# A change to a kernel

A Trainium2 kernel in raw Bass. Each change is traced through the code before it is run; then its result is given, and at the end why.

## The inputs

From the reference program:

~~~python
kernel_name = 'mk_flamingo_gated_d4_seqx_r8_4c2d30'
~~~

The reference program's inputs, by name, type and shape:

~~~text
x: float32 [16, 56, 256]
ctx_512: float32 [16, 1500, 64]
g_xattn: float32 [4]
g_ffn: float32 [4]
L0_xattn_Wq: float32 [256, 256]
L0_xattn_Wkv_expand: float32 [512, 64]
L0_xattn_Wout: float32 [256, 256]
L0_ffn_router_weight: float32 [64, 256]
L0_ffn_router_bias: float32 [64]
L0_ffn_expert_bias: float32 [64, 256]
L1_xattn_Wq: float32 [2048, 256]
L1_xattn_w_kc_q: float32 [16, 128, 192]
L1_xattn_w_kc_kv: float32 [16, 128, 64]
L1_xattn_W_qr: float32 [16, 192, 64]
L1_xattn_W_kr: float32 [16, 64, 64]
L1_xattn_Wo: float32 [256, 2048]
L1_ffn_w_gate: float32 [1024, 256]
L1_ffn_w_up: float32 [1024, 256]
L1_ffn_w_down: float32 [256, 1024]
L2_xattn_Wq: float32 [2048, 256]
L2_xattn_w_kc_q: float32 [16, 128, 192]
L2_xattn_w_kc_kv: float32 [16, 128, 64]
L2_xattn_W_qr: float32 [16, 192, 64]
L2_xattn_W_kr: float32 [16, 64, 64]
L2_xattn_Wo: float32 [256, 2048]
L2_ffn_SU_ug: float32 [256]
L2_ffn_SU_dp: float32 [1024]
L2_ffn_Wscale_ug: float32 [2048]
L2_ffn_Wscale_dp: float32 [256]
L2_ffn_W_up: float32 [1024, 256]
L2_ffn_W_gate: float32 [1024, 256]
L2_ffn_W_down: float32 [256, 1024]
L3_xattn_Wq: float32 [256, 256]
L3_xattn_Wkv_expand: float32 [512, 64]
L3_xattn_Wout: float32 [256, 256]
L3_ffn_router_w: float32 [8, 256]
L3_ffn_w_gate_up: float32 [8, 256, 1024]
L3_ffn_w_down: float32 [8, 512, 256]
L3_ffn_shared_gate_up: float32 [256, 1024]
L3_ffn_shared_down: float32 [512, 256]
~~~

## The kernel

This version passes the check below. Parts that the changes do not touch are left out, as marked.

~~~python
from contextlib import ExitStack
import numpy as np
import concourse.bass as bass
from concourse import mybir
F32 = mybir.dt.float32
F32R = mybir.dt.float32r
BF16 = mybir.dt.bfloat16
ACT = mybir.ActivationFunctionType
ALU = mybir.AluOpType
X = mybir.AxisListType.X
B, S, C = 16, 56, 256
T = B * S
TP = 2 * S
NT = T // TP
HALF = T // 2
CC = C // 128
LK, DC = 1500, 64
NH = 16
HP = NH // 2
HD = C // NH
SK = 64
KT, KP = 12, 125
DQ = 192
# ... lines 24 to 26 left out
SLOT_TILES = (T - NE) // 128 + NE
# ... lines 28 to 31 left out
def constants():
    def tables(length, dim):
# ... lines 34 to 36 left out
    def hadamard(n):
        h = np.ones((1, 1), np.float32)
        while h.shape[0] < n:
            h = np.block([[h, h], [h, -h]])
        return np.ascontiguousarray(h, np.float32)
# ... lines 42 to 47 stand in the diff
    turned = np.where(i < DQ // 2, 1, -1).astype(np.float32) * sin[:, (i + DQ // 2) % DQ]
    c["rope_q"] = np.ascontiguousarray(
        np.stack([cos[:, i], turned])[:, :, :3 * 128].reshape(2, S, 3, 128).transpose(3, 0, 2, 1)).astype(np.float32)
# ... lines 51 to 60 left out
        self.eng, self.sem, self.n = eng, sem, 0
# ... lines 62 to 65 left out
class Alloc:
    def __init__(self, nc, ctx, stage):
        self.nc, self.ctx, self.stage = nc, ctx, stage
    def sb(self, name, shape, dt=F32):
        return self.ctx.enter_context(self.nc.sbuf_tensor(f"{self.stage}_{name}", shape, dt))
    def ps(self, name, shape, dt=F32):
        return self.ctx.enter_context(self.nc.psum_tensor(f"{self.stage}_{name}", shape, dt))
    def sem(self, name):
        s = self.nc.alloc_semaphore(f"{self.stage}_{name}")
        USED.append(s)
        return s
# ... lines 77 to 81 left out
class Norm:
    def __init__(self, nc, a, g, turned=None):
# ... lines 84 to 89 left out
        self.turned = turned or a.ps("ln_turned", [128, 2, 512])
# ... lines 91 to 96 left out
        self.xnT_ready = a.sem("ln_xnT_ready")
    def vector(self, dve):
# ... lines 99 to 105 left out
        dve.reciprocal(self.rstd[:, :], self.std[:, :]).then_inc(self.scale_ready, 1)
# ... lines 107 to 113 left out
    def scalar(self, act):
        g = self.g
        act.wait_ge(self.mv_ready, NT)
        act.activation(self.std[:, :], self.mv[:, :, 1], ACT.Sqrt, bias=g.eps[0:TP, 0:1]).then_inc(self.std_ready, 1)
        for t in range(NT):
            act.wait_ge(self.turned_ready, t + 1)
            act.copy(g.xnT[:, :, t * TP:(t + 1) * TP],
                     self.turned[:, t % 2, 0:2 * TP].rearrange("p (c n) -> p c n", c=CC)).then_inc(self.xnT_ready, 1)
# ... lines 122 to 134 left out
        came = a.sem("came")
# ... lines 136 to 140 left out
            def _(sp):
                sp.dma_start(g.x[:, :, :], d["x"].rearrange("(t p) c -> p t c", p=TP)).then_inc(came, 16)
                sp.dma_start(g.ident[:, :], d["ident"]).then_inc(came, 16)
                sp.dma_start(raw[:, 0:4], d["g_xattn"].partition_broadcast(128)).then_inc(came, 16)
                sp.dma_start(raw[:, 4:8], d["g_ffn"].partition_broadcast(128)).then_inc(came, 16)
            @block.vector
            def _(dve):
                dve.memset(g.eps[:, :], EPS).then_inc(set_, 1)
            @block.scalar
            def _(act):
                act.wait_ge(came, 64)
                act.activation(g.gates[:, :], raw[:, :], ACT.Tanh).then_inc(done, 1)
# ... lines 153 to 158 left out
            def _(sp):
                sp.dma_start(out.rearrange("(t p) c -> p t c", p=TP), g.x[:, :, :]).then_inc(stored, 16)
                sp.wait_ge(stored, 16)
def causal_attention(nc, g, d, layer, magnitudes=None, ahead=None):
    gate = g.gates[0:TP, layer:layer + 1]
    NP = B // 2
    with ExitStack() as ctx:
        a = Alloc(nc, ctx, f"xattn{layer}")
        wq = a.sb("wq", [128, CC, C])
# ... lines 168 to 185 left out
        norm = Norm(nc, a, g)
# ... lines 187 to 189 left out
        ps_y = a.ps("ps_y", [128, 512])
        came = a.sem("came")
        zeroed = a.sem("zeroed")
        prod = a.sem("prod")
        taken = a.sem("taken")
        keys_ready = a.sem("keys_ready")
        scores_done = a.sem("scores_done")
# ... lines 197 to 200 left out
        turned = a.sem("turned")
# ... lines 202 to 208 left out
        with nc.Block() as block:
# ... lines 210 to 348 left out
            def _(dve):
# ... lines 350 to 367 left out
                def normalise(p):
# ... lines 369 to 375 left out
                def add(p):
# ... lines 377 to 387 left out
def top8_ffn(nc, g, d):
    E = 64
    gate = g.gates[0:TP, 4:5]
    with ExitStack() as ctx:
# ... lines 392 to 403 left out
        norm = Norm(nc, a, g)
        ps_l = a.ps("ps_l", [128, 512])
        ps_t = a.ps("ps_t", [128, 2, 512])
        ps_y = a.ps("ps_y", [128, 2, 512])
        came = a.sem("came")
# ... lines 409 to 412 left out
        turned = a.sem("turned")
# ... lines 414 to 417 left out
        with nc.Block() as block:
            @block.sync
            def _(sp):
                sp.dma_start(rw[:, :, :], d["L0_rw"].rearrange("(c p) n -> p c n", p=128)).then_inc(came, 16)
                sp.dma_start(bias[:, :], d["L0_rb"].partition_broadcast(TP)).then_inc(came, 16)
                sp.dma_start(eb[:, :], d["L0_eb"]).then_inc(came, 16)
            @block.tensor
            def _(pe):
                norm.tensor(pe)
                pe.wait_ge(came, 48)
                for t in range(NT):
                    pe.wait_ge(norm.xnT_ready, t + 1)
# ... lines 430 to 434 left out
                for t in range(NT):
                    if t >= 2:
                        pe.wait_ge(wT_ready, t - 1)
                    pe.transpose(ps_t[0:E, t % 2, 0:TP], e[:, t, :], g.ident[0:TP, 0:TP]).then_inc(turned, 1)
# ... lines 439 to 441 left out
                    pe.matmul(ps_y[0:TP, t % 2, 0:C], wT[:, t, :], eb[:, :], start=True, stop=True).then_inc(y_done, 1)
            @block.scalar
            def _(act):
                norm.scalar(act)
                act.wait_ge(shifted, 1)
                act.activation(e[:, :, :], e[:, :, :], ACT.Exp).then_inc(exp_done, 1)
                for t in range(NT):
                    act.wait_ge(turned, t + 1)
                    act.copy(wT[:, t, :], ps_t[0:E, t % 2, 0:TP]).then_inc(wT_ready, 1)
            @block.vector
            def _(dve):
# ... lines 453 to 460 left out
                dve.tensor_tensor(e[:, :, :], e[:, :, :], wide(mx[:, :]), ALU.subtract).then_inc(shifted, 1)
# ... lines 462 to 471 left out
                for t in range(NT):
# ... lines 473 to 477 left out
                    step(dve.scalar_tensor_tensor(out=g.x[:, t, :], in0=y[:, t, :], scalar=gate, in1=g.x[:, t, :],
                                                  op0=ALU.mult, op1=ALU.add))
# ... lines 480 to 487 stand in the diff
            pe.wait_ge(f["taken"], j - 1)
        for e in range(2):
            last = pe.matmul(f["ps"][64 * e:64 * e + 64, j % 2, 0:C], wkv[:, 2 * j + e, :], wo[:, 2 * j + e, :],
                             start=True, stop=True)
        last.then_inc(f["folded"], 1)
def out_weights_scalar(act, f, fold):
    for j in range(HP):
        act.wait_ge(f["folded"], j + 1)
        act.copy(fold[:, j, :], f["ps"][:, j % 2, 0:C]).then_inc(f["taken"], 1)
def queries_plain(nc, g, d, q, fold):
    IC = DQ // 2
    with ExitStack() as ctx:
# ... lines 500 to 560 stand in the diff
                    for h in range(2):
                        if n >= 2:
# ... lines 563 to 565 left out
                                             start=(c == 0), stop=(c == CC - 1))
                        last.then_inc(q_done, 1)
# ... lines 568 to 584 stand in the diff
                    act.copy(q[:, j, h * HALF:(h + 1) * HALF], ps_q[:, n % 2, 0:HALF]).then_inc(q_taken, 1)
            @block.vector
            def _(dve):
                norm.vector(dve)
def queries_roped(nc, g, d, q, fold):
    with ExitStack() as ctx:
# ... lines 591 to 598 stand in the diff
        G = a.sb("G", [128, CC, NH * DQ])
# ... lines 600 to 616 stand in the diff
                sp.dma_start(wkv[:, :, :], d["L2_wkv"].rearrange("k (h n) -> k h n", h=NH)).then_inc(came_o, 16)
# ... lines 618 to 648 stand in the diff
                        pe.wait_ge(u_ready, 2 * n - 2)
                    for c in range(CC):
                        at = (3 * j + t) * 128
# ... lines 652 to 663 left out
                for n in range(6 * HP + 1):
                    if n < 6 * HP:
                        wide(n)
                    if n >= 1:
# ... lines 668 to 694 stand in the diff
                        dve.wait_ge(u_used, n - 1)
                    for v in range(2):
# ... lines 697 to 699 left out
                                          ALU.mult).then_inc(u_ready, 1)
def latent_attention(nc, g, d, layer, q):
# ... lines 702 to 708 stand in the diff
        raw = [a.sb(f"raw{u}", [KP, KT, DC]) for u in range(2)]
# ... lines 710 to 716 stand in the diff
        qB = [a.sb(f"qB{u}", [128, G8], F32R) for u in range(2)]
        w = [a.sb(f"w{u}", [KP, G8]) for u in range(2)]
        mx = a.sb("mx", [128, 2, QTL])
        osb = a.sb("osb", [128, G8])
        rec = a.sb("rec", [64, G8])
        psW = a.ps("psW", [128, 3, 512])
# ... lines 723 to 732 stand in the diff
            body(0, 0)
            body(1, 1)
            with eng.Fori(1, B // 2 - 1) as i:
                body(2 * i, 0)
                body(2 * i + 1, 1)
            body(B - 2, 0)
            body(B - 1, 1)
        with nc.Block() as block:
# ... lines 741 to 761 stand in the diff
                    for lo, hi in ((0, 32), (32, 0)):
                        last = pool.tensor_tensor(turned_half[:, :, lo:lo + 32], raw[u][:, :, hi:hi + 32],
                                                  rope[:, 1, :, lo:lo + 32], ALU.mult)
# ... lines 765 to 781 stand in the diff
                        pe.wait_ge(max_ready, b * QTL + j)
                    for m in range(3):
# ... lines 784 to 786 left out
                def turn_maxima(b, u):
                    pe.wait_ge(max_ready, b * QTL + QTL)
# ... lines 789 to 792 left out
                def scores(b, u, t):
                    if t == 0:
                        pe.wait_ge(row_ready, b + 1)
                        pe.wait_ge(kB_ready, b + 1)
                        pe.wait_ge(qB_ready, b + 1)
                    wait_from(pe, exp_done, b * KT + t)
                    at = slice(t * KP, (t + 1) * KP)
# ... lines 800 to 802 left out
                    last.then_inc(scores_done, 1)
                def attend(b, u, t):
# ... lines 805 to 810 stand in the diff
                                         start=(t == 0), stop=(t == KT - 1))
                    if t == KT - 1:
                        last.then_inc(av_done, 1)
                def batch(b, u):
                    ahead = not (isinstance(b, int) and b == B - 1)
                    for t in range(KT):
                        scores(b, u, t)
                        if t >= 1:
# ... lines 819 to 831 stand in the diff
                each_batch(pe, batch)
# ... lines 833 to 858 stand in the diff
                    act.activation(w[t % 2][:, :].rearrange("p (h n) -> p h n", h=2), psS[0:KP, :, 0:GH],
                                   ACT.Exp).then_inc(exp_done, 1)
                def batch(b, u):
                    ahead = not (isinstance(b, int) and b == B - 1)
                    for t in range(KT):
# ... lines 864 to 898 stand in the diff
                        hi = qA[u][e * 64:e * 64 + 64, :].rearrange("p (j e s) -> p j e s", e=2, s=S)[:, :, e, :]
# ... lines 900 to 951 stand in the diff
        a = Alloc(nc, ctx, f"out{layer}")
        ps = a.ps("ps", [128, 2, 512])
        y_done, x_done = a.sem("y_done"), a.sem("x_done")
        with nc.Block() as block:
            @block.tensor
            def _(pe):
                for t in range(NT):
                    if t >= 2:
                        pe.wait_ge(x_done, t - 1)
                    for j in range(HP):
                        last = pe.matmul(ps[0:TP, t % 2, 0:C], q[:, j, t * TP:(t + 1) * TP], fold[:, j, :],
                                         start=(j == 0), stop=(j == HP - 1))
                    last.then_inc(y_done, 1)
            @block.vector
            def _(dve):
                for t in range(NT):
                    dve.wait_ge(y_done, t + 1)
                    dve.scalar_tensor_tensor(out=g.x[:, t, :], in0=ps[0:TP, t % 2, 0:C], scalar=gate, in1=g.x[:, t, :],
                                             op0=ALU.mult, op1=ALU.add).then_inc(x_done, 1)
# ... lines 971 to 978 left out
def butterflies(eng, step, v, w):
    src, dst = v, w
    for h in (4, 2, 1):
        pick = lambda t, k: t.rearrange("p (a u h) n -> p u a h n", u=2, h=h)[:, k, :, :, :]
# ... lines 983 to 985 left out
        src, dst = dst, src
    return src
def ternary_ffn(nc, g, d):
    gate = g.gates[0:TP, 5:6]
    NF = FF // 128
    with ExitStack() as ctx:
# ... lines 992 to 1016 left out
        ps_y = a.ps("ps_y", [128, 2, 512])
        norm = Norm(nc, a, g, ps_t)
        came, came_w = a.sem("came"), a.sem("came_w")
# ... lines 1020 to 1024 left out
        with nc.Block() as block:
            @block.sync
            def _(sp):
                sp.dma_start(wf[:, 0, :].rearrange("p (c n) -> p c n", c=CC), d["L1_gate"].rearrange("(c p) n -> p c n", p=128)).then_inc(came_w, 16)
                sp.dma_start(wf[:, 1, :].rearrange("p (c n) -> p c n", c=CC), d["L1_up"].rearrange("(c p) n -> p c n", p=128)).then_inc(came_w, 16)
                sp.dma_start(wf[:, 2, :].rearrange("p (c n) -> p c n", c=NF), d["L1_down"].rearrange("(c p) n -> p c n", p=128)).then_inc(came_w, 16)
                sp.dma_start(had256[:, :, :], d["had256"].rearrange("(c p) n -> p c n", p=128)).then_inc(came, 16)
                sp.dma_start(had128[:, :], d["had128"]).then_inc(came, 16)
                sp.dma_start(part[:, :], d["lanes"]).then_inc(came, 16)
            @block.gpsimd
            def _(pool):
                pool.memset(onesm[:, :], 1.0).then_inc(ready, 1)
                pool.tensor_copy(identb[:, :], g.ident[:, :]).then_inc(ready, 1)
# ... lines 1038 to 1131 left out
            def _(dve):
# ... lines 1133 to 1172 left out
                def quantise(t):
                    at = slice(t, t + 1)
# ... lines 1175 to 1184 left out
                def add(t):
# ... lines 1186 to 1216 left out
        ps_g = a.ps("ps_g", [128, 2, 512])
        ps_d = a.ps("ps_d", [128, 2, 512])
        norm = Norm(nc, a, g)
        came = a.sem("came")
# ... lines 1221 to 1225 left out
            def _(sp):
                chunks = lambda v: v.rearrange("(c p) n -> p c n", p=128)
                for dst, src in ((wd[:, :, :], chunks(d["L2_down"])), (had128[:, :], d["had128"]), (had256[:, :, :], chunks(d["had256"])),
                                 (su_ug[:, :], d["L2_su_ug"]), (su_dp[:, :], d["L2_su_dp"]), (sc_ug[:, :], d["L2_sc_ug"]),
                                 (sc_dp[:, :], d["L2_sc_dp"].partition_broadcast(128)),
                                 (wu[:, :, :], chunks(d["L2_up"])), (wg[:, :, :], chunks(d["L2_gate"]))):
                    sp.dma_start(dst, src).then_inc(came, 16)
            @block.gpsimd
            def _(pool):
                pool.wait_ge(came, 144)
                got = butterflies(pool, Chain(pool, pool_chain), wd[:, :, :], wd2[:, :, :])
                pool.memset(s[:, :, :], 0.0).then_inc(wd_ready, 1)
# ... lines 1238 to 1319 left out
def experts_ffn(nc, g, d):
    F4 = F3 // 128
    gate = g.gates[0:TP, 7:8]
    with ExitStack() as ctx:
# ... lines 1324 to 1326 left out
        before = a.sb("before", [TP, TP])
        numbers = a.sb("numbers", [1, SLOT_TILES])
        ones = a.sb("ones", [TP, TP])
# ... lines 1330 to 1332 left out
        first = a.sb("first", [TP, NT])
# ... lines 1334 to 1347 left out
        rows = a.sb("rows", [128, SLOT_TILES, C])
# ... lines 1349 to 1351 left out
        norm = Norm(nc, a, g)
        ps_d = a.ps("ps_d", [128, 2, 512])
        ps_u = a.ps("ps_u", [128, 2, 512])
        ps_g = a.ps("ps_g", [128, 2, 512])
# ... lines 1356 to 1359 left out
            a.sem(n) for n in ("came", "shared_came", "wdn_came", "cleared", "zero_stored", "l_done", "top_ready", "sg_ready",
                               "xs_ready", "own_ready", "places_done", "slots_ready", "scattered", "first_came", "rest_came",
                               "g_done", "u_done", "s_ready", "h_ready", "turned", "xT_ready", "gate_done", "up_done", "silu_done",
                               "inner_ready", "inner_turned", "innerT_ready", "down_done", "y_ready", "y_stored", "o_done", "x_done", "dve_chain"))
# ... lines 1364 to 1368 left out
        with nc.Block() as block:
# ... lines 1370 to 1521 left out
            def _(dve):
# ... lines 1523 to 1585 left out
                for t in range(NT):
                    dve.wait_ge(o_done, t + 1)
                    dve.scalar_tensor_tensor(out=g.x[:, t, :], in0=ps_d[0:TP, t % 2, 0:C], scalar=gate, in1=g.x[:, t, :],
                                             op0=ALU.mult, op1=ALU.add).then_inc(x_done, 1)
                for t in range(NT):
                    dve.wait_ge(gathered[t], 16)
                    dve.wait_ge(x_done, t + 1)
                    dve.scalar_tensor_tensor(out=g.x[:, t, :], in0=g.xn[:, t, :], scalar=gate, in1=g.x[:, t, :],
                                             op0=ALU.mult, op1=ALU.add).then_inc(x_done, 1)
# ... lines 1595 to 1603 left out
        g.ident = a.sb("ident", [128, 128])
# ... lines 1605 to 1623 left out
def layouts(i):
    f = lambda v: np.ascontiguousarray(v)
    r = {"x": f(i["x"].reshape(T, C)), "g_xattn": f(i["g_xattn"].reshape(1, 4)), "g_ffn": f(i["g_ffn"].reshape(1, 4))}
    first = i["ctx_512"][:, :SK].transpose(2, 0, 1)
    r["ctx_first"] = f(np.stack([first, first], 2).reshape(DC, B * 2 * SK))
    for n in (0, 3):
        r[f"L{n}_wq"] = f(i[f"L{n}_xattn_Wq"].T)
        r[f"L{n}_kv"] = f(i[f"L{n}_xattn_Wkv_expand"].T)
        r[f"L{n}_wo"] = f(i[f"L{n}_xattn_Wout"].T)
# ... lines 1633 to 1638 stand in the diff
        r[f"L{n}_wq"] = f(w["Wq"].reshape(NH, HK, C).transpose(1, 0, 2).reshape(HK, NH * C))
        r[f"L{n}_wkrT"] = f(w["W_kr"].transpose(2, 0, 1).reshape(64, NH * DC))
        r[f"L{n}_wkv"] = f(w["w_kc_kv"].transpose(1, 0, 2).reshape(HK, NH * DC))
        r[f"L{n}_wo"] = f(w["Wo"].reshape(C, NH, HK).transpose(2, 1, 0).reshape(HK, NH * C))
        wqrT = w["W_qr"].transpose(2, 0, 1)
# ... lines 1644 to 1646 left out
        else:
            half = DQ // 2
            turned = np.concatenate([wqrT[:, :, half:], wqrT[:, :, :half]], 2)
# ... lines 1650 to 1673 left out
~~~

## The check

Each version is built for the chip and then run in the instruction-level simulator with its race detector on. The run must end, and the outputs must be finite and agree with the reference within bounds. A version can fail by a data race, a semaphore race, a deadlock, NaN or inf, wrong values, a read of memory that it has not written, or a refusal by the build. The simulator fills memory that was never written with NaN and refuses most reads of bytes that still belong to an earlier tile.

## Change 1, to the kernel above

~~~diff
--- before.py
+++ after.py
@@ -42,6 +42,8 @@
     c = {"ident": np.eye(128, dtype=np.float32), "had256": hadamard(256), "had128": hadamard(128)}
     cos, sin = tables(LK, DC)
     signed = np.concatenate([-sin[:, :DC // 2], sin[:, DC // 2:]], 1)
+    c["rope_kT"] = np.ascontiguousarray(
+        np.concatenate([cos.T, signed.T]).reshape(2 * DC, KP, KT).transpose(0, 2, 1).reshape(2 * DC, LK))
     c["rope_k"] = np.stack([cos, signed]).reshape(2, KP, KT * DC)
     cos, sin = tables(S, DQ)
     i = np.arange(QT * 128) % DQ
@@ -480,8 +482,8 @@
 def wait_from(eng, sem, value):
     if not (isinstance(value, int) and value <= 0):
         eng.wait_ge(sem, value)
-def latent_outputs(a):
-    return dict(ps=a.ps("ps_fold", [128, 2, 512]), folded=a.sem("folded"), taken=a.sem("folded_taken"))
+def latent_outputs(a, norm):
+    return dict(ps=norm.turned, folded=a.sem("folded"), taken=a.sem("folded_taken"))
 def out_weights_tensor(pe, f, wkv, wo):
     for j in range(HP):
         if j >= 2:
@@ -500,61 +502,80 @@
         a = Alloc(nc, ctx, "q1")
         wq = a.sb("wq", [128, NH, C])
         wcqT = a.sb("wcqT", [IC, 2, NH, HK])
-        wqrT = a.sb("wqrT", [64, NH, DQ])
-        wkrT = a.sb("wkrT", [64, NH, DC])
+        wqrT = a.sb("wqrT", [128, HP, DQ])
+        wkrT = a.sb("wkrT", [128, HP, 2, DC])
         wkv = a.sb("wkv", [128, NH, DC])
         wo = a.sb("wo", [128, NH, C])
         z = a.sb("z", [IC, 2, 2, 2, DC])
-        y = a.sb("y", [128, 2, 2, DC])
+        y = a.sb("y", [128, 2, 2, 2, DC])
         aw = a.sb("a", [128, HP, CC, 2, DC])
         norm = Norm(nc, a, g)
-        f = latent_outputs(a)
-        ps_z = a.ps("ps_z", [128, 512])
-        ps_y = a.ps("ps_y", [128, 512])
+        f = latent_outputs(a, norm)
+        ps_z = a.ps("ps_z", [128, 2, 512])
+        ps_y = a.ps("ps_y", [128, 2, 512])
         ps_q = a.ps("ps_q", [128, 2, 512])
-        came, came_o = a.sem("came"), a.sem("came_o")
+        zeroed, came_r, came, came_o = a.sem("zeroed"), a.sem("came_r"), a.sem("came"), a.sem("came_o")
         z_done, z_ready, y_done, y_ready, a_done, a_ready, q_done, q_taken = (
             a.sem(n) for n in ("z_done", "z_ready", "y_done", "y_ready", "a_done", "a_ready", "q_done", "q_taken"))
         with nc.Block() as block:
             @block.sync
             def _(sp):
-                sp.dma_start(wqrT[:, :, :], d["L1_wqrT"].rearrange("r (h i) -> r h i", h=NH)).then_inc(came, 16)
-                sp.dma_start(wkrT[:, :, :], d["L1_wkrT"].rearrange("r (h e) -> r h e", h=NH)).then_inc(came, 16)
+                for e in range(2):
+                    sp.dma_start(wqrT[64 * e:64 * e + 64, :, :],
+                                 d["L1_wqrT"].rearrange("r (j e i) -> r j e i", j=HP, e=2)[:, :, e, :]).then_inc(came_r, 16)
+                sp.wait_ge(zeroed, 1)
+                for e in range(2):
+                    sp.dma_start(wkrT[64 * e:64 * e + 64, :, e, :],
+                                 d["L1_wkrT"].rearrange("r (j e n) -> r j e n", j=HP, e=2)[:, :, e, :]).then_inc(came_r, 16)
                 sp.dma_start(wcqT[:, :, :, :], d["L1_wcqT"].rearrange("i (u h k) -> i u h k", u=2, h=NH)).then_inc(came, 16)
                 sp.dma_start(wq[:, :, :], d["L1_wq"].rearrange("k (h n) -> k h n", h=NH)).then_inc(came, 16)
                 sp.dma_start(wkv[:, :, :], d["L1_wkv"].rearrange("k (h n) -> k h n", h=NH)).then_inc(came_o, 16)
                 sp.dma_start(wo[:, :, :], d["L1_wo"].rearrange("k (h n) -> k h n", h=NH)).then_inc(came_o, 16)
+            @block.gpsimd
+            def _(pool):
+                pool.memset(wkrT[:, :, :, :], 0.0).then_inc(zeroed, 1)
             @block.tensor
             def _(pe):
-                pe.wait_ge(came, 64)
-                for j in range(HP):
-                    if j >= 1:
-                        pe.wait_ge(z_ready, j)
+                norm.tensor(pe)
+                def fold_z(j):
+                    if j >= 2:
+                        pe.wait_ge(z_ready, j - 1)
+                    for u in range(2):
+                        last = pe.matmul(ps_z[0:IC, j % 2, u * 128:(u + 1) * 128], wqrT[:, j, u * IC:(u + 1) * IC],
+                                         wkrT[:, j, :, :], start=True, stop=True)
+                    last.then_inc(z_done, 1)
+                def fold_y(j):
+                    pe.wait_ge(z_ready, j + 1)
+                    if j >= 2:
+                        pe.wait_ge(y_ready, j - 1)
                     for e in range(2):
                         for u in range(2):
-                            at = (2 * e + u) * DC
-                            last = pe.matmul(ps_z[0:IC, at:at + DC], wqrT[:, 2 * j + e, u * IC:(u + 1) * IC],
-                                             wkrT[:, 2 * j + e, :], start=True, stop=True)
-                    last.then_inc(z_done, 1)
-                    pe.wait_ge(z_ready, j + 1)
-                    if j >= 1:
-                        pe.wait_ge(a_ready, j)
-                    for e in range(2):
-                        for u in range(2):
-                            last = pe.matmul(ps_y[:, e * DC:(e + 1) * DC], wcqT[:, u, 2 * j + e, :], z[:, j % 2, e, u, :],
+                            last = pe.matmul(ps_y[:, j % 2, e * 128:(e + 1) * 128], wcqT[:, u, 2 * j + e, :], z[:, j % 2, u, :, :],
                                              start=(u == 0), stop=(u == 1))
                     last.then_inc(y_done, 1)
+                def fold_a(j):
                     pe.wait_ge(y_ready, j + 1)
+                    if j >= 2:
+                        pe.wait_ge(a_ready, j - 1)
                     for c in range(CC):
                         for e in range(2):
-                            at = 128 + (2 * c + e) * DC
-                            last = pe.matmul(ps_y[:, at:at + DC], wq[:, 2 * j + e, c * 128:(c + 1) * 128],
-                                             y[:, j % 2, e, :], start=True, stop=True)
+                            at = (2 * c + e) * 128
+                            last = pe.matmul(ps_q[:, j % 2, at:at + 128], wq[:, 2 * j + e, c * 128:(c + 1) * 128],
+                                             y[:, j % 2, e, :, :], start=True, stop=True)
                     last.then_inc(a_done, 1)
+                pe.wait_ge(came_r, 64)
+                for n in range(HP + 2):
+                    if n < HP:
+                        fold_z(n)
+                    if 1 <= n <= HP:
+                        if n == 1:
+                            pe.wait_ge(came, 32)
+                        fold_y(n - 1)
+                    if n >= 2:
+                        fold_a(n - 2)
                 pe.wait_ge(came_o, 32)
+                pe.wait_ge(norm.xnT_ready, NT)
                 out_weights_tensor(pe, f, wkv, wo)
-                norm.tensor(pe)
-                pe.wait_ge(norm.xnT_ready, NT)
                 pe.wait_ge(a_ready, HP)
                 n = 0
                 for j in range(HP):
@@ -568,17 +589,31 @@
                         n += 1
             @block.scalar
             def _(act):
-                for j in range(HP):
+                norm.scalar(act)
+                def take_z(j):
                     act.wait_ge(z_done, j + 1)
                     if j >= 2:
                         act.wait_ge(y_done, j - 1)
-                    act.copy(z[:, j % 2, :, :, :], ps_z[0:IC, 0:4 * DC].rearrange("p (e u n) -> p e u n", e=2, u=2)).then_inc(z_ready, 1)
+                    act.copy(z[:, j % 2, :, :, :].rearrange("p u e n -> p (u e n)"), ps_z[0:IC, j % 2, 0:256]).then_inc(z_ready, 1)
+                def take_y(j):
                     act.wait_ge(y_done, j + 1)
-                    act.copy(y[:, j % 2, :, :], ps_y[:, 0:2 * DC].rearrange("p (e n) -> p e n", e=2)).then_inc(y_ready, 1)
+                    if j >= 2:
+                        act.wait_ge(a_done, j - 1)
+                    act.copy(y[:, j % 2, :, :, :].rearrange("p u e n -> p (u e n)"), ps_y[:, j % 2, 0:256]).then_inc(y_ready, 1)
+                def take_a(j):
                     act.wait_ge(a_done, j + 1)
-                    act.copy(aw[:, j, :, :, :], ps_y[:, 128:128 + 4 * DC].rearrange("p (c e n) -> p c e n", c=2, e=2)).then_inc(a_ready, 1)
+                    src = ps_q[:, j % 2, :].rearrange("p (c e v n) -> p c e v n", c=CC, e=2, v=2)
+                    for e in range(2):
+                        last = act.copy(aw[:, j, :, e, :], src[:, :, e, e, :])
+                    last.then_inc(a_ready, 1)
+                for n in range(HP + 2):
+                    if n < HP:
+                        take_z(n)
+                    if 1 <= n <= HP:
+                        take_y(n - 1)
+                    if n >= 2:
+                        take_a(n - 2)
                 out_weights_scalar(act, f, fold)
-                norm.scalar(act)
                 for n in range(2 * HP):
                     j, h = n // 2, n % 2
                     act.wait_ge(q_done, n + 1)
@@ -591,8 +626,8 @@
         a = Alloc(nc, ctx, "q2")
         wq = a.sb("wq", [128, NH, C])
         wcq = a.sb("wcq", [128, NH, DQ])
-        wqrT = a.sb("wqrT", [64, 2, NH, DQ])
-        wkrT = a.sb("wkrT", [64, NH, DC])
+        wqrT = a.sb("wqrT", [128, 2, HP, 2, DQ])
+        wkrT = a.sb("wkrT", [128, HP, 2, DC])
         wkv = a.sb("wkv", [128, NH, DC])
         wo = a.sb("wo", [128, NH, C])
         rope = a.sb("rope", [128, 2, 3, S])
@@ -600,17 +635,22 @@
         z = a.sb("z", [128, HP, 3, 2, 2, DC])
         ur = a.sb("u_roped", [128, 2, 2, HALF])
         norm = Norm(nc, a, g)
-        f = latent_outputs(a)
+        f = latent_outputs(a, norm)
         ps_g = a.ps("ps_g", [128, 2, 512])
         ps_q = a.ps("ps_q", [128, 2, 512])
-        came, came_o = a.sem("came"), a.sem("came_o")
+        came_r, came, came_o = a.sem("came_r"), a.sem("came"), a.sem("came_o")
         zeroed, z_done, z_ready, g_done, g_ready, u_done, u_ready, q_done, q_taken, u_used = (
             a.sem(n) for n in ("zeroed", "z_done", "z_ready", "g_done", "g_ready", "u_done", "u_ready", "q_done", "q_taken", "u_used"))
         with nc.Block() as block:
             @block.sync
             def _(sp):
-                sp.dma_start(wqrT[:, :, :, :], d["L2_wqrT"].rearrange("r (v h i) -> r v h i", v=2, h=NH)).then_inc(came, 16)
-                sp.dma_start(wkrT[:, :, :], d["L2_wkrT"].rearrange("r (h e) -> r h e", h=NH)).then_inc(came, 16)
+                sp.wait_ge(zeroed, 2)
+                for e in range(2):
+                    for v in range(2):
+                        sp.dma_start(wqrT[64 * e:64 * e + 64, v, :, e, :],
+                                     d["L2_wqrT"].rearrange("r (v j e i) -> r v j e i", v=2, j=HP, e=2)[:, v, :, e, :]).then_inc(came_r, 16)
+                    sp.dma_start(wkrT[64 * e:64 * e + 64, :, e, :],
+                                 d["L2_wkrT"].rearrange("r (j e n) -> r j e n", j=HP, e=2)[:, :, e, :]).then_inc(came_r, 16)
                 sp.dma_start(wcq[:, :, :], d["L2_wcq"].rearrange("k (h i) -> k h i", h=NH)).then_inc(came, 16)
                 sp.dma_start(wq[:, :, :], d["L2_wq"].rearrange("k (h n) -> k h n", h=NH)).then_inc(came, 16)
                 sp.dma_start(rope[:, :, :, :], d["rope_q"]).then_inc(came, 16)
@@ -618,31 +658,34 @@
                 sp.dma_start(wo[:, :, :], d["L2_wo"].rearrange("k (h n) -> k h n", h=NH)).then_inc(came_o, 16)
             @block.gpsimd
             def _(pool):
-                pool.memset(z[:, :, :, :, :, :], 0.0).then_inc(zeroed, 1)
+                pool.memset(wkrT[:, :, :, :], 0.0).then_inc(zeroed, 1)
+                pool.memset(wqrT[:, :, :, :, :], 0.0).then_inc(zeroed, 1)
             @block.tensor
             def _(pe):
-                pe.wait_ge(came, 80)
-                for j in range(HP):
-                    if j >= 2:
-                        pe.wait_ge(z_ready, j - 1)
-                    for v in range(2):
-                        for t, e, i0, i1, row in ((0, 0, 0, 128, 0), (1, 0, 128, 192, 0), (1, 1, 0, 64, 64), (2, 1, 64, 192, 0)):
-                            at = (2 * t + v) * DC
-                            last = pe.matmul(ps_g[row:row + i1 - i0, j % 2, at:at + DC], wqrT[:, v, 2 * j + e, i0:i1],
-                                             wkrT[:, 2 * j + e, :], start=True, stop=True)
+                norm.tensor(pe)
+                pe.wait_ge(came_r, 96)
+                for n in range(2 * HP):
+                    j, v = n // 2, n % 2
+                    if n >= 2:
+                        pe.wait_ge(z_ready, n - 1)
+                    for t in range(3):
+                        last = pe.matmul(ps_q[:, n % 2, t * 128:(t + 1) * 128],
+                                         wqrT[:, v, j, :, :].rearrange("p e i -> p (e i)")[:, t * 128:(t + 1) * 128],
+                                         wkrT[:, j, :, :], start=True, stop=True)
                     last.then_inc(z_done, 1)
-                pe.wait_ge(z_ready, HP)
-                for n in range(2 * NH):
-                    h, c = n // 2, n % 2
-                    if n >= 2:
-                        pe.wait_ge(g_ready, n - 1)
-                    pe.matmul(ps_g[:, n % 2, 0:DQ], wq[:, h, c * 128:(c + 1) * 128], wcq[:, h, :],
-                              start=True, stop=True).then_inc(g_done, 1)
+                pe.wait_ge(came, 48)
+                for h in range(NH):
+                    if h >= 2:
+                        pe.wait_ge(g_ready, h - 1)
+                    for c in range(CC):
+                        last = pe.matmul(ps_g[:, h % 2, c * DQ:(c + 1) * DQ], wq[:, h, c * 128:(c + 1) * 128], wcq[:, h, :],
+                                         start=True, stop=True)
+                    last.then_inc(g_done, 1)
                 pe.wait_ge(came_o, 32)
+                pe.wait_ge(norm.xnT_ready, NT)
                 out_weights_tensor(pe, f, wkv, wo)
-                norm.tensor(pe)
-                pe.wait_ge(norm.xnT_ready, NT)
-                pe.wait_ge(g_ready, 2 * NH)
+                pe.wait_ge(z_ready, 2 * HP)
+                pe.wait_ge(g_ready, NH)
                 def wide(n):
                     j, h, t = n // 6, n // 3 % 2, n % 3
                     if n >= 2:
@@ -668,27 +711,22 @@
                         narrow(n - 1)
             @block.scalar
             def _(act):
-                act.wait_ge(zeroed, 1)
-                for j in range(HP):
-                    act.wait_ge(z_done, j + 1)
-                    src = ps_g[:, j % 2, 0:6 * DC].rearrange("p (t v n) -> p t v n", t=3, v=2)
-                    act.copy(z[:, j, 0, :, 0, :], src[:, 0, :, :])
-                    act.copy(z[:, j, 2, :, 1, :], src[:, 2, :, :])
-                    act.copy(z[0:64, j, 1, :, 0, :], src[0:64, 1, :, :])
-                    act.copy(z[64:128, j, 1, :, 1, :], src[64:128, 1, :, :]).then_inc(z_ready, 1)
-                for n in range(2 * NH):
-                    h, c = n // 2, n % 2
-                    act.wait_ge(g_done, n + 1)
-                    act.copy(G[:, c, h * DQ:(h + 1) * DQ], ps_g[:, n % 2, 0:DQ]).then_inc(g_ready, 1)
+                norm.scalar(act)
+                for n in range(2 * HP):
+                    act.wait_ge(z_done, n + 1)
+                    act.copy(z[:, n // 2, :, n % 2, :, :].rearrange("p t e n -> p t (e n)"),
+                             ps_q[:, n % 2, 0:3 * 128].rearrange("p (t n) -> p t n", t=3)).then_inc(z_ready, 1)
+                for h in range(NH):
+                    act.wait_ge(g_done, h + 1)
+                    act.copy(G[:, :, h * DQ:(h + 1) * DQ], ps_g[:, h % 2, 0:CC * DQ].rearrange("p (c n) -> p c n", c=CC)).then_inc(g_ready, 1)
                 out_weights_scalar(act, f, fold)
-                norm.scalar(act)
                 for n in range(2 * HP):
                     act.wait_ge(u_used, 3 * n + 3)
                     act.copy(q[:, n // 2, (n % 2) * HALF:(n % 2 + 1) * HALF], ps_q[:, n % 2, 0:HALF]).then_inc(q_taken, 1)
             @block.vector
             def _(dve):
                 norm.vector(dve)
-                dve.wait_ge(came, 80)
+                dve.wait_ge(came, 48)
                 for n in range(6 * HP):
                     dve.wait_ge(u_done, n + 1)
                     if n >= 2:
@@ -702,7 +740,7 @@
     G8 = NH * S
     GH = G8 // 2
     QTL = G8 // 128
-    MAX_FROM = 3
+    MAX_FROM = 2
     with ExitStack() as ctx:
         a = Alloc(nc, ctx, f"latent{layer}")
         rope = a.sb("rope", [KP, 2, KT, DC])
@@ -710,7 +748,8 @@
         turned_half = a.sb("turned_half", [KP, KT, DC])
         rows = [a.sb(f"rows{u}", [KP, KT, DC]) for u in range(2)]
         val = [a.sb(f"val{u}", [KP, KT, 128]) for u in range(2)]
-        split = a.sb("split", [KP, KT, 128])
+        ropeT = a.sb("ropeT", [DC, 2, LK])
+        rawT = [a.sb(f"rawT{u}", [DC, 2, LK]) for u in range(2)]
         kA = [a.sb(f"kA{u}", [128, LK], F32R) for u in range(2)]
         kB = [a.sb(f"kB{u}", [128, LK], F32R) for u in range(2)]
         qA = [a.sb(f"qA{u}", [128, G8], F32R) for u in range(2)]
@@ -723,10 +762,11 @@
         psS = a.ps("psS", [128, 2, 512])
         psO = a.ps("psO", [128, 2, 512])
         raw_came = [a.sem(f"raw_came{u}") for u in range(2)]
-        names = ("tables", "ones", "roped", "val_ready", "hi_ready", "split_ready", "k_turned", "kA_ready", "kB_ready", "qA_ready", "qB_ready",
+        rawT_came = [a.sem(f"rawT_came{u}") for u in range(2)]
+        names = ("tables", "tablesT", "filled", "ones", "roped", "val_ready", "productT", "ropedT", "first_keys", "hi_ready", "kA_ready", "kB_ready", "qA_ready", "qB_ready",
                  "max_scores", "max_ready", "row_turned", "row_ready", "scores_done", "exp_done", "av_done",
                  "o_copied", "rec_ready", "o_ready", "pool_chain")
-        (tables, ones, roped, val_ready, hi_ready, split_ready, k_turned, kA_ready, kB_ready, qA_ready, qB_ready,
+        (tables, tablesT, filled, ones, roped, val_ready, productT, ropedT, first_keys, hi_ready, kA_ready, kB_ready, qA_ready, qB_ready,
          max_scores, max_ready, row_turned, row_ready, scores_done, exp_done, av_done,
          o_copied, rec_ready, o_ready, pool_chain) = (a.sem(n) for n in names)
         def each_batch(eng, body):
@@ -741,21 +781,22 @@
             @block.sync
             def _(sp):
                 ctx_rows = d["ctx"].rearrange("b (p n) -> p b n", p=KP)
+                ctx_cols = d["ctx_cols"].rearrange("b (p n) -> p b n", p=DC)
                 def load(b, u):
                     wait_from(sp, roped, b - 1)
                     sp.dma_start(raw[u][:, :, :].rearrange("p t e -> p (t e)"),
                                  ctx_rows[:, bass.ds(b, 1), :].rearrange("p b n -> p (b n)")).then_inc(raw_came[u], 16)
+                    wait_from(sp, kA_ready, b - 1)
+                    for to, v, at, n in ((0, 0, 0, DC), (0, 1, DC // 2, DC // 2), (DC // 2, 1, 0, DC // 2)):
+                        sp.dma_start(rawT[u][to:to + n, v, :], ctx_cols[at:at + n, bass.ds(b, 1), :].rearrange("p b n -> p (b n)")).then_inc(rawT_came[u], 16)
+                sp.dma_start(ropeT[:, :, :], d["rope_kT"].rearrange("(v p) n -> p v n", v=2)).then_inc(tablesT, 16)
                 sp.dma_start(rope[:, :, :, :], d["rope_k"].rearrange("v p (t e) -> p v t e", t=KT)).then_inc(tables, 16)
                 each_batch(sp, load)
             @block.gpsimd
             def _(pool):
-                for u in range(2):
-                    pool.memset(val[u][:, :, DC:128], 1.0).then_inc(ones, 1)
-                pool.wait_ge(tables, 16)
                 def rope_rows(b, u):
                     pool.wait_ge(raw_came[u], (b // 2 if isinstance(b, int) else (b - u) // 2) * 16 + 16)
                     wait_from(pool, val_ready, b - 1)
-                    wait_from(pool, split_ready, b - 1)
                     wait_from(pool, roped, b)
                     v = rows[u][:, :, :]
                     pool.tensor_tensor(v, raw[u][:, :, :], rope[:, 0, :, :], ALU.mult)
@@ -765,17 +806,27 @@
                     last.then_inc(pool_chain, 1)
                     pool.wait_ge(pool_chain, b + 1)
                     pool.tensor_tensor(v, v, turned_half[:, :, :], ALU.add).then_inc(roped, 1)
-                each_batch(pool, rope_rows)
+                def rope_keys(b, u):
+                    pool.wait_ge(rawT_came[u], (b // 2 if isinstance(b, int) else (b - u) // 2) * 48 + 48)
+                    pool.tensor_tensor(rawT[u][:, :, :], rawT[u][:, :, :], ropeT[:, :, :], ALU.mult).then_inc(productT, 1)
+                    pool.wait_ge(productT, b)
+                    pool.tensor_tensor(rawT[u][:, 0, :], rawT[u][:, 0, :], rawT[u][:, 1, :], ALU.add).then_inc(ropedT, 1)
+                def rope_batch(b, u):
+                    if isinstance(b, int) and b == 0:
+                        pool.wait_ge(tables, 16)
+                        rope_rows(b, u)
+                        for v in range(2):
+                            pool.memset(val[v][:, :, DC:128], 1.0).then_inc(ones, 1)
+                        pool.wait_ge(tablesT, 16)
+                    else:
+                        rope_keys(b, u)
+                        rope_rows(b, u)
+                each_batch(pool, rope_batch)
             @block.tensor
             def _(pe):
-                def turn_context(b, u):
-                    pe.wait_ge(split_ready, b + 1)
-                    wait_from(pe, row_ready, b)
-                    for t in range(KT):
-                        last = pe.transpose(psW[:, t // 4, (t % 4) * KP:(t % 4 + 1) * KP], split[:, t, :], g.ident[0:KP, 0:KP])
-                    last.then_inc(k_turned, 1)
                 def score_for_max(b, u, j):
                     if j == 0:
+                        wait_from(pe, row_ready, b)
                         pe.wait_ge(kA_ready, b + 1)
                         pe.wait_ge(qA_ready, b + 1)
                     else:
@@ -805,6 +856,7 @@
                     pe.wait_ge(exp_done, b * KT + t + 1)
                     if t == 0:
                         pe.wait_ge(val_ready, b + 1)
+                        pe.wait_ge(ones, 2)
                         wait_from(pe, o_copied, 2 * b)
                     for h in range(2):
                         last = pe.matmul(psO[:, h, 0:GH], val[u][:, t, :], w[t % 2][:, h * GH:(h + 1) * GH],
@@ -819,13 +871,10 @@
                             attend(b, u, t - 1)
                         elif not (isinstance(b, int) and b == 0):
                             attend(b - 1, 1 - u, KT - 1)
-                        if ahead and t == 1:
-                            turn_context(b + 1, 1 - u)
                         if ahead and MAX_FROM <= t < MAX_FROM + QTL:
                             score_for_max(b + 1, 1 - u, t - MAX_FROM)
                         if ahead and t == MAX_FROM + QTL:
                             turn_maxima(b + 1, 1 - u)
-                turn_context(0, 0)
                 for j in range(QTL):
                     score_for_max(0, 0, j)
                 turn_maxima(0, 0)
@@ -833,26 +882,19 @@
                 attend(B - 1, 1, KT - 1)
             @block.scalar
             def _(act):
-                def spread_queries(b, u):
-                    wait_from(act, scores_done, (b - 1) * KT)
-                    for e in range(2):
-                        src = q[e * 64:e * 64 + 64, :, bass.ds(b * S, S)]
-                        for r in range(2):
-                            last = act.copy(qA[u][r * 64:r * 64 + 64, :].rearrange("p (j e s) -> p j e s", e=2, s=S)[:, :, e, :], src)
-                    last.then_inc(qA_ready, 1)
-                def take_context(b, u):
-                    act.wait_ge(k_turned, b + 1)
-                    act.copy(kA[u][:, :].rearrange("p (m n) -> p m n", m=3), psW[:, :, 0:500]).then_inc(kA_ready, 1)
+                def copy_keys(b, u):
+                    act.wait_ge(kA_ready, b + 1)
+                    act.copy(kB[u][0:64, :], kA[u][0:64, :].bitcast(F32)).then_inc(kB_ready, 1)
                 def take_maxima(b, u):
                     act.wait_ge(row_turned, b + 1)
-                    act.wait_ge(ones, 6)
+                    act.wait_ge(filled, 4)
                     act.mul(qB[u][64:65, :], psW[:, :, :].rearrange("p a n -> p (a n)")[0:1, 0:G8], -1.0).then_inc(row_ready, 1)
                 def copy_values(b, u):
                     act.wait_ge(roped, b + 1)
                     act.copy(val[u][:, :, 0:DC], rows[u][:, :, :]).then_inc(val_ready, 1)
                 def take_attended(b):
                     act.wait_ge(av_done, b + 1)
-                    wait_from(act, o_ready, 4 * b)
+                    wait_from(act, o_ready, 2 * b)
                     act.copy(osb[:, 0:GH], psO[:, 0, 0:GH]).then_inc(o_copied, 1)
                 def exp(b, u, t):
                     act.wait_ge(scores_done, b * KT + t + 1)
@@ -864,35 +906,38 @@
                         exp(b, u, t)
                         if t == 0 and not (isinstance(b, int) and b == 0):
                             take_attended(b - 1)
-                        if ahead and t == 0:
-                            spread_queries(b + 1, 1 - u)
                         if ahead and t == 2:
-                            take_context(b + 1, 1 - u)
+                            copy_keys(b + 1, 1 - u)
                         if ahead and t == 3:
                             copy_values(b + 1, 1 - u)
                         if ahead and t == MAX_FROM + QTL:
                             take_maxima(b + 1, 1 - u)
                 copy_values(0, 0)
-                spread_queries(0, 0)
-                take_context(0, 0)
+                copy_keys(0, 0)
                 take_maxima(0, 0)
                 each_batch(act, batch)
                 take_attended(B - 1)
             @block.vector
             def _(dve):
                 for u in range(2):
-                    dve.memset(kB[u][64:128, :].bitcast(F32), 0.0).then_inc(ones, 1)
-                    dve.memset(qB[u][64:128, :].bitcast(F32), 0.0).then_inc(ones, 1)
-                dve.wait_ge(ones, 6)
+                    dve.memset(kB[u][64:128, :].bitcast(F32), 0.0).then_inc(filled, 1)
+                    dve.memset(qB[u][64:128, :].bitcast(F32), 0.0).then_inc(filled, 1)
+                dve.wait_ge(filled, 4)
                 for u in range(2):
-                    dve.memset(kB[u][64:65, :].bitcast(F32), 1.0).then_inc(ones, 1)
-                def split_context(b, u):
-                    dve.wait_ge(roped, b + 1)
-                    wait_from(dve, k_turned, b)
-                    v = rows[u][:, :, :]
-                    dve.tensor_copy(split[:, :, 0:DC].bitcast(F32R), v).then_inc(hi_ready, 1)
+                    dve.memset(kB[u][64:65, :].bitcast(F32), 1.0).then_inc(filled, 1)
+                def split_keys(b, u):
+                    wait_from(dve, ropedT, b)
+                    wait_from(dve, scores_done, (b - 1) * KT)
+                    wait_from(dve, kB_ready, b - 1)
+                    dve.tensor_copy(kA[u][0:64, :], rawT[u][:, 0, :]).then_inc(hi_ready, 1)
                     dve.wait_ge(hi_ready, b + 1)
-                    dve.tensor_tensor(split[:, :, DC:128], v, split[:, :, 0:DC], ALU.subtract).then_inc(split_ready, 1)
+                    dve.tensor_tensor(kA[u][64:128, :], rawT[u][:, 0, :], kA[u][0:64, :].bitcast(F32), ALU.subtract).then_inc(kA_ready, 1)
+                def spread_queries(b, u):
+                    for e in range(2):
+                        src = q[e * 64:e * 64 + 64, :, bass.ds(b * S, S)]
+                        for r in range(2):
+                            last = dve.tensor_copy(qA[u][r * 64:r * 64 + 64, :].rearrange("p (j e s) -> p j e s", e=2, s=S)[:, :, e, :], src)
+                    last.then_inc(qA_ready, 1)
                 def split_queries(b, u):
                     dve.wait_ge(qA_ready, b + 1)
                     for e in range(2):
@@ -900,52 +945,57 @@
                         last = dve.tensor_tensor(qB[u][0:64, :].rearrange("p (j e s) -> p j e s", e=2, s=S)[:, :, e, :],
                                                  q[e * 64:e * 64 + 64, :, bass.ds(b * S, S)], hi.bitcast(F32), ALU.subtract)
                     last.then_inc(qB_ready, 1)
-                def copy_keys(b, u):
-                    dve.wait_ge(kA_ready, b + 1)
-                    dve.tensor_copy(kB[u][0:64, :], kA[u][0:64, :].bitcast(F32)).then_inc(kB_ready, 1)
                 def maximum(b, u, j):
                     dve.wait_ge(max_scores, b * QTL + j + 1)
                     dve.tensor_reduce(mx[:, u, j:j + 1], psW[:, :, 0:500], mybir.AxisListType.XY, ALU.max).then_inc(max_ready, 1)
                 def empty(b):
                     dve.wait_ge(av_done, b + 1)
-                    wait_from(dve, o_ready, 4 * b)
+                    wait_from(dve, o_ready, 2 * b)
                     dve.tensor_copy(osb[:, GH:G8], psO[:, 1, 0:GH]).then_inc(o_copied, 1)
-                def normalise(b, h):
-                    half = slice(h * GH, (h + 1) * GH)
-                    dve.wait_ge(o_copied, 2 * b + 2)
-                    dve.reciprocal(rec[:, half], osb[64:128, half]).then_inc(rec_ready, 1)
-                    dve.wait_ge(rec_ready, 2 * b + h + 1)
+                def invert(b, j):
+                    at = slice(j * 128, (j + 1) * 128)
+                    if j == 0:
+                        dve.wait_ge(o_copied, 2 * b + 2)
+                    dve.reciprocal(rec[:, at], osb[64:128, at]).then_inc(rec_ready, 1)
+                def normalise(b):
+                    dve.wait_ge(rec_ready, (b + 1) * QTL)
                     for e in range(2):
                         pick = lambda v: v.rearrange("p (j e s) -> p j e s", e=2, s=S)[:, :, e, :]
-                        dve.tensor_tensor(q[e * 64:e * 64 + 64, h * HP // 2:(h + 1) * HP // 2, bass.ds(b * S, S)],
-                                          pick(osb[0:64, half]), pick(rec[:, half]), ALU.mult).then_inc(o_ready, 1)
+                        dve.tensor_tensor(q[e * 64:e * 64 + 64, :, bass.ds(b * S, S)], pick(osb[0:64, :]), pick(rec[:, :]),
+                                          ALU.mult).then_inc(o_ready, 1)
                 def batch(b, u):
                     first = isinstance(b, int) and b == 0
                     ahead = not (isinstance(b, int) and b == B - 1)
                     if not first:
                         empty(b - 1)
                     if ahead:
+                        split_keys(b + 1, 1 - u)
+                        spread_queries(b + 1, 1 - u)
+                    for j in range(QTL):
+                        if ahead:
+                            maximum(b + 1, 1 - u, j)
+                        if not first:
+                            invert(b - 1, j)
+                    if ahead:
                         split_queries(b + 1, 1 - u)
                     if not first:
-                        normalise(b - 1, 0)
-                    if ahead:
-                        copy_keys(b + 1, 1 - u)
-                        for j in range(QTL):
-                            maximum(b + 1, 1 - u, j)
-                    if not first:
-                        normalise(b - 1, 1)
-                    if not (isinstance(b, int) and b >= B - 2):
-                        split_context(b + 2, u)
-                split_context(0, 0)
-                split_queries(0, 0)
-                copy_keys(0, 0)
+                        normalise(b - 1)
+                dve.wait_ge(rawT_came[0], 48)
+                dve.wait_ge(tablesT, 16)
+                dve.tensor_tensor(rawT[0][:, :, :], rawT[0][:, :, :], ropeT[:, :, :], ALU.mult).then_inc(first_keys, 1)
+                dve.wait_ge(first_keys, 1)
+                dve.tensor_tensor(rawT[0][:, 0, :], rawT[0][:, 0, :], rawT[0][:, 1, :], ALU.add).then_inc(first_keys, 1)
+                dve.wait_ge(first_keys, 2)
+                split_keys(0, 0)
+                spread_queries(0, 0)
                 for j in range(QTL):
                     maximum(0, 0, j)
-                split_context(1, 1)
+                split_queries(0, 0)
                 each_batch(dve, batch)
                 empty(B - 1)
-                normalise(B - 1, 0)
-                normalise(B - 1, 1)
+                for j in range(QTL):
+                    invert(B - 1, j)
+                normalise(B - 1)
 def latent_output(nc, g, layer, q, fold):
     gate = g.gates[0:TP, layer:layer + 1]
     with ExitStack() as ctx:
@@ -1633,6 +1683,7 @@
     r["L0_rw"] = f(i["L0_ffn_router_weight"].T)
     r["L0_rb"] = f(i["L0_ffn_router_bias"].reshape(1, 64))
     r["L0_eb"] = f(i["L0_ffn_expert_bias"])
+    r["ctx_cols"] = f(i["ctx_512"].reshape(B, KP, KT, DC).transpose(0, 3, 2, 1).reshape(B, DC * LK))
     r["ctx"] = f(i["ctx_512"].reshape(B, LK * DC))
     for n in (1, 2):
         w = {k: i[f"L{n}_xattn_{k}"] for k in ("Wq", "w_kc_q", "w_kc_kv", "W_qr", "W_kr", "Wo")}
~~~

### Trace

1. Hunks in order.
- `constants`/`layouts`: new DRAM inputs `rope_kT` and `ctx_cols`.
- `latent_outputs` takes `norm` and uses `norm.turned` as the fold PSUM.
- `queries_plain`: `wqrT`/`wkrT` on 128 partitions (`wkrT` block diagonal), `ps_z`/`ps_y` two banks, new `came_r`/`zeroed`, a three-stage pipeline, norm moved first.
- `queries_roped`: block-diagonal weights, z through `ps_q`, G one head per bank.
- `latent_attention`: `split` and `turn_context` are gone; `ropeT`, `rawT`, `split_keys`, `copy_keys` on ScalarE, `spread_queries` on VectorE, `invert`/`normalise`, `MAX_FROM = 2`.

2. Layout of the new inputs. `rope_kT` reshapes position into (KP, KT) and transposes, so column t*125+p is position p*12+t. `ctx_cols` transposes to (B, DC, KT, KP), the same order. `raw[p,t,e]` also holds position p*12+t, so values match keys tile by tile. The three DMAs put rows 0:64 in v=0, source rows 32:64 in rows 0:32 and source rows 0:32 in rows 32:64 of v=1. All bytes of `rawT[u]` are written, and `signed` carries the sign.

3. PSUM in `queries_plain`: turned 2 + z 2 + y 2 + q 2 = 8 banks; before it was 2+2+1+1+2 = 8. In `queries_roped` the printed ones come to 6.

4. Does the fold overwrite turned tiles still being read? `pe.wait_ge(norm.xnT_ready, NT)` stands before `out_weights_tensor`, and xnT_ready rises on each ScalarE copy out of `turned`. All NT copies have finished.

5. Block-diagonal z, plain. `wkrT` is zeroed by Pool, and SP waits `zeroed` 1 before loading the diagonals. `came_r` gets 4×16 = 64, the value PE waits for. Columns (e,n) receive only head 2j+e. The ScalarE copy order (u,e,n) matches column u*128+e*64+n. `came` is 32 for two loads.

6. Plain pipeline slots. PE n=0: z0; n=1: z1, y0; n=2: z2 (z_ready 1), y1, a0. ScalarE n=2: take_z2 needs z_done 3 and y_done 1, take_y1, take_a0 needs a_done 1. At n=3 fold_y(2) needs y_ready 1 and take_y(2) needs y_done 3 and a_done 1. The last trip n=9 does only a7, with a_ready 6. No cycle. Slot reuse of z, y, ps_z, ps_y, ps_q always waits the count that ends trip j-2. `src[:, :, e, e, :]` picks the matching half out of 4×128 = 512 columns, one bank. The groups in ps_y close (u=1) before the next start clears the bank's bits. Query matmuls into `ps_q` come after a_ready 8.

7. Roped. `zeroed` reaches 2 before SP loads; `came_r` = 2×(2+1)×16 = 96. Rows (e,i) in chunks of 128 against (e,n): cross terms are zero, which replaces the former memset of z, and the copy writes every byte of `z[:, j, :, v]`. `came` is 48 for wcq, wq and rope; VectorE waits 48 too. G: 2×192 = 384 columns in a bank, slot freed by g_ready h-1. `z_ready` 16 and `g_ready` 16 precede `wide`, so both banks are free. Lines inside `wide`/`narrow` are left out.

8. SBUF in latent: 6144 rope, 6144 raw, 3072, 6144, 12288 val, 12000 ropeT, 24000 rawT, 24000 kA/kB, 14336 qA/qB, 7168 w, 7224 rest = about 122.5 KB. With q 28672, fold 8192 and the global tiles, well below the 208 KiB of the Trainium skill's SBUF page.

9. `rawT` life. Load(b) waits `kA_ready` b-1, meaning split_keys(b-2) finished reading. Semaphore: three DMAs share one, but only the full 48 per trip is waited for, and the next three on it come after that wait has passed. Batch 0 is roped by VectorE (`first_keys` 1, 2), so Pool counts from batch 1: productT is b after batch b and `wait_ge(productT, b)` matches; ropedT is b, as `split_keys` expects. Pool first touches `rawT[0]` at b=2, after rawT_came[0] 96.

10. `kA` reuse: for b, readers were score_for_max(b-2) and scores(b-2) on PE, covered by scores_done (b-1)*12, and copy_keys(b-2) and VectorE's own subtraction of b-2, covered by kB_ready b-1. The subtraction reads both SBUF inputs at partition 0 and writes at 64, so no quadrant mismatch between inputs. Hi is waited for through `hi_ready` b+1.

11. `spread_queries` lost its scores_done wait. On the VectorE queue it follows `split_keys(b)`, which waits the same value. qB and its row 64 are likewise covered: PE turns the maxima of b after all scores of b-2.

12. Row 64 of kB: is the 1.0 ordered before PE now that `kB_ready` comes from ScalarE? scores also waits `qB_ready`, raised by a VectorE op behind the memsets in a strict FIFO queue. ScalarE's `kA_ready` wait sits behind them too. `filled` 4 guards qB's row.

13. psW: the row_ready wait that was in `turn_context` is now at j == 0 of `score_for_max`; later j wait max_ready. Seven tiles at t = 2..8, turn at t = 9 < 12; ScalarE takes it at 9.

14. Values: `split_ready` left Pool's waits, and `split` with it; rows[u] now has only copy_values as reader, val_ready b-1. The ones memsets moved behind rope_rows(0); PE waits `ones` 2 before the first attend. They touch columns 64:128, disjoint from the copied ones.

15. Normalise: o_ready is now 2 per batch, and both waits use 2*b. rec reuse: empty(b-1) waits o_ready 2(b-1), so normalise(b-2) is done. `rec_ready` (b+1)*7 matches seven inverts of 128 columns = 896.

16. Deadlock run, batch b: VectorE empty(b-1) needs attend(b-1,11), issued by PE at t=0; then split_keys, spread; PE t=2 needs those. ScalarE copy_keys at t=2 needs kA_ready b+2, already in reach. Invert 0 needs o_copied 2b, given by ScalarE at t=0. split_queries(b+1) follows the maxima and feeds scores of b+1. Batch 15 skips all ahead parts. Batch 0's Pool order (rows, ones, tablesT, keys 1) waits only on DMAs.

17. Operand forms: PE takes `wkrT[:, j, :, :]`, 3-D moving against a 2-D output of 128 columns. The access pattern is contiguous and counts agree; builder behaviour on rank is not printed, so it carries a little risk.

18. No fault was followed to an end. The riskiest new access is PE's read of kB with its copy now on ScalarE, closed by `pe.wait_ge(qB_ready, b + 1)`, together with `rawT` reuse, closed by `wait_from(sp, kA_ready, b - 1)`. The version is expected to pass.

Verdict before the run: it passes the check (chance of passing: 86 in 100).

### Result

The version passed the check.

## Why change 1 passed

A near version failed with a semaphore race:

~~~text
SemaphoreRace: DVE (I-2979) waits for semaphore $177 latent1_productT >= 1, which can be met by DVE (I-2977) (incremented it to 1) and also by Pool (I-1659) (incremented it to 2): on hardware the wait may pass after either.
~~~

From that version to this one:

~~~diff
--- before.py
+++ after.py
@@ -764,8 +764,8 @@
         raw_came = [a.sem(f"raw_came{u}") for u in range(2)]
         rawT_came = [a.sem(f"rawT_came{u}") for u in range(2)]
-        names = ("tables", "tablesT", "filled", "ones", "roped", "val_ready", "productT", "ropedT", "hi_ready", "kA_ready", "kB_ready", "qA_ready", "qB_ready",
+        names = ("tables", "tablesT", "filled", "ones", "roped", "val_ready", "productT", "ropedT", "first_keys", "hi_ready", "kA_ready", "kB_ready", "qA_ready", "qB_ready",
                  "max_scores", "max_ready", "row_turned", "row_ready", "scores_done", "exp_done", "av_done",
                  "o_copied", "rec_ready", "o_ready", "pool_chain")
-        (tables, tablesT, filled, ones, roped, val_ready, productT, ropedT, hi_ready, kA_ready, kB_ready, qA_ready, qB_ready,
+        (tables, tablesT, filled, ones, roped, val_ready, productT, ropedT, first_keys, hi_ready, kA_ready, kB_ready, qA_ready, qB_ready,
          max_scores, max_ready, row_turned, row_ready, scores_done, exp_done, av_done,
          o_copied, rec_ready, o_ready, pool_chain) = (a.sem(n) for n in names)
@@ -810,5 +810,5 @@
                     pool.wait_ge(rawT_came[u], (b // 2 if isinstance(b, int) else (b - u) // 2) * 48 + 48)
                     pool.tensor_tensor(rawT[u][:, :, :], rawT[u][:, :, :], ropeT[:, :, :], ALU.mult).then_inc(productT, 1)
-                    pool.wait_ge(productT, b + 1)
+                    pool.wait_ge(productT, b)
                     pool.tensor_tensor(rawT[u][:, 0, :], rawT[u][:, 0, :], rawT[u][:, 1, :], ALU.add).then_inc(ropedT, 1)
                 def rope_batch(b, u):
@@ -927,5 +927,5 @@
                     dve.memset(kB[u][64:65, :].bitcast(F32), 1.0).then_inc(filled, 1)
                 def split_keys(b, u):
-                    dve.wait_ge(ropedT, b + 1)
+                    wait_from(dve, ropedT, b)
                     wait_from(dve, scores_done, (b - 1) * KT)
                     wait_from(dve, kB_ready, b - 1)
@@ -983,7 +983,8 @@
                 dve.wait_ge(rawT_came[0], 48)
                 dve.wait_ge(tablesT, 16)
-                dve.tensor_tensor(rawT[0][:, :, :], rawT[0][:, :, :], ropeT[:, :, :], ALU.mult).then_inc(productT, 1)
-                dve.wait_ge(productT, 1)
-                dve.tensor_tensor(rawT[0][:, 0, :], rawT[0][:, 0, :], rawT[0][:, 1, :], ALU.add).then_inc(ropedT, 1)
+                dve.tensor_tensor(rawT[0][:, :, :], rawT[0][:, :, :], ropeT[:, :, :], ALU.mult).then_inc(first_keys, 1)
+                dve.wait_ge(first_keys, 1)
+                dve.tensor_tensor(rawT[0][:, 0, :], rawT[0][:, 0, :], rawT[0][:, 1, :], ALU.add).then_inc(first_keys, 1)
+                dve.wait_ge(first_keys, 2)
                 split_keys(0, 0)
                 spread_queries(0, 0)
~~~

The place where it could most easily have broken is the roping of the first keys. The keys of batch 0 are roped on VectorE, and those of every later batch in Pool's `rope_keys`. Both engines do the same two steps, product then sum, and each has a wait between them.

In the near version VectorE's product also raised `productT`, and VectorE waited for `productT >= 1`. Pool's product for batch 1 raises the same semaphore, and no printed wait places it after VectorE's. The message names exactly this: the wait can be met by "DVE (I-2977)" and also by "Pool (I-1659)". Had Pool's increment come first, VectorE's sum could have started before its own product was finished (not run).

This version gives batch 0 its own semaphore: `.then_inc(first_keys, 1)`, `dve.wait_ge(first_keys, 1)`, then `dve.wait_ge(first_keys, 2)` before `split_keys(0, 0)`. Only VectorE raises it. `productT` and `ropedT` are then raised by Pool alone, once per batch from batch 1, so `pool.wait_ge(productT, b)` and `wait_from(dve, ropedT, b)` count correctly; at b = 0 the latter issues no wait. `ropedT` was shared in the same way in the near version; the message does not name it, so a second race there is only likely.

The rule, that a wait must not be one which unordered increments of two engines can each meet, comes from the message.

On a chip. No chip run of this version is shown, and a pass in the simulator leaves that open.

The trace in hindsight. Step 9 decided it: it places batch 0 on `first_keys` and counts `productT` and `ropedT` from batch 1. It recounts the values, but does not ask whether two engines could meet one wait, which is what the near version failed on.

Steps 14 and 16 hold three false statements. Step 14, "rows[u] now has only copy_values as reader": Pool's own add also reads `v`, in place. Step 16, "given by ScalarE at t=0": ScalarE gives one of the two `o_copied` increments of a batch, `empty` on VectorE the other. Step 16, "waits only on DMAs": Pool also waits for its own `pool_chain` and `productT`. Step 18 is incomplete: `qB_ready` orders the 1.0 row of `kB` before PE's read, but not, for batch 0, ScalarE's copy, which is ordered by `pe.wait_ge(kB_ready, b + 1)`. None changes the outcome.

Step 7 left `wide` and `narrow` unseen, and step 17 left operand rank open; the pass settles both for build and simulator.

To carry over. When a change moves the first trip of a loop to another engine, check that no wait on a semaphore which both engines raise can be met in more than one way by their unordered increments (a semaphore of its own for the first trip ensures this), and, where the first trip has its own semaphore, that the loop's waits are recounted from the second trip.
